# A change to a kernel

A Trainium2 kernel in Tile for eight cores. Each change is traced through the code before it is run; then its result is given, and at the end why.

## The inputs

From the reference program:

~~~python
kernel_name = 'mk_hybrid_d1_jaxref_r8_39ab5f'
~~~

The reference program's inputs, by name, type and shape, before any split over the cores:

~~~text
L0_attn_a_content: bfloat16 [4, 1024, 128]
L0_attn_a_Wq: bfloat16 [128, 128]
L0_attn_a_Wk: bfloat16 [128, 128]
L0_attn_a_Wv: bfloat16 [128, 128]
L0_attn_b_w_qkv: bfloat16 [384, 128]
L0_attn_b_w_out: bfloat16 [128, 128]
L0_attn_b_b_out: bfloat16 [128]
L0_ffn_router_w: bfloat16 [128, 8]
L0_ffn_expert_bias: bfloat16 [8]
L0_ffn_w1: bfloat16 [8, 128, 128]
L0_ffn_w2: bfloat16 [8, 128, 128]
L0_ffn_w3: bfloat16 [8, 128, 128]
L0_ffn_sw1: bfloat16 [128, 128]
L0_ffn_sw2: bfloat16 [128, 128]
L0_ffn_sw3: bfloat16 [128, 128]
~~~

## The kernel

This version passes the check below. Lines that stand in the diff are not repeated here, as marked.

~~~python
import math
import numpy as np
import concourse.bass as bass
import concourse.tile as tile
from concourse import mybir
F32 = mybir.dt.float32
BF16 = mybir.dt.bfloat16
I32 = mybir.dt.int32
U32 = mybir.dt.uint32
ALU = mybir.AluOpType
AF = mybir.ActivationFunctionType
AX = mybir.AxisListType
P = 128
H = 16
HD = 8
NE = 8
EPS = 1e-5
SCALE = HD ** -0.5
GROUPS = [list(range(8))]
def input_shard_spec():
    return {}
def _rope_table():
    inv = (1.0 / 10000.0 ** (np.arange(0, HD, 2, dtype=np.float32) / np.float32(HD))).astype(np.float32)
    t = np.arange(1024, dtype=np.float32)
    fr = t[:, None] * inv[None, :]
    c = np.cos(fr).T.astype(np.float32)
    s = np.sin(fr).T.astype(np.float32)
    cc = np.tile(np.concatenate([c, c], axis=0), (H, 1))
    ss = np.tile(np.concatenate([s, s], axis=0), (H, 1))
    return np.ascontiguousarray(np.stack([cc, ss], axis=1).reshape(P, 2, 2, 512).astype(np.float32))
def kernel(tc, ins, outs):
    nc = tc.nc
    out = outs[0]
    x_in = ins["L0_attn_a_content"].rearrange("b (h n) d -> b h n d", h=2)
    rtab = nc.inline_tensor(_rope_table())
    htab = nc.inline_tensor(np.repeat((np.arange(8) % 2).astype(np.float32), P).reshape(8, P, 1))
    pid = nc.sync.partition_id()
    batch, half = pid // 2, pid % 2
    vpid = nc.vector.partition_id()
    from contextlib import ExitStack
# ... lines 41 to 47 stand in the diff
        def mps(shape, dt=F32):
# ... lines 49 to 54 stand in the diff
        hmask = cp.tile([P, H, P], BF16, name="hmask")
        iota_e = cp.tile([P, NE], F32, name="iota_e")
        nc.gpsimd.memset(ones[:], 1.0)
        nc.gpsimd.affine_select(out=ident[:], in_=ones[:], pattern=[[-1, P]], compare_op=ALU.is_equal, fill=0.0, base=0, channel_multiplier=1)
# ... lines 59 to 71 stand in the diff
        wq_raw = cp.tile([P, 4, P], BF16, name="wq_raw")
        nc.sync.dma_start(out=wq_raw[:, 0:3, :], in_=ins["L0_attn_b_w_qkv"].rearrange("(b e) d -> e b d", e=P))
        nc.sync.dma_start(out=wq_raw[:, 3, :], in_=ins["L0_attn_b_w_out"][:, :])
# ... lines 75 to 81 stand in the diff
        nc.gpsimd.dma_start(out=bout[:], in_=ins["L0_attn_b_b_out"].rearrange("(o e) -> o e", o=1).broadcast_to([P, P]))
        w1 = cp.tile([P, 9, P], BF16, name="w1")
        w3 = cp.tile([P, 9, P], BF16, name="w3")
        w2 = cp.tile([P, 9, P], BF16, name="w2")
# ... lines 86 to 92 stand in the diff
        def rsqrt(mv, n):
            v = wk.tile([P, n], F32, name="rs_v", tag=f"rs_v{n}")
            y = wk.tile([P, n], F32, name="rs_y", tag=f"rs_y{n}")
            t = wk.tile([P, n], F32, name="rs_t", tag=f"rs_t{n}")
            nc.vector.tensor_scalar(out=v[:], in0=mv[:, :, 1], scalar1=EPS, scalar2=None, op0=ALU.add)
            nc.vector.tensor_scalar(out=y[:].bitcast(I32), in0=v[:].bitcast(I32), scalar1=1, scalar2=None, op0=ALU.logical_shift_right)
            nc.vector.tensor_scalar(out=y[:].bitcast(I32), in0=y[:].bitcast(I32), scalar1=-1.0, scalar2=float(0x5F3759DF), op0=ALU.mult, op1=ALU.add)
            for _ in range(2):
                nc.vector.tensor_tensor(out=t[:], in0=y[:], in1=y[:], op=ALU.mult)
# ... lines 102 to 214 stand in the diff
                                    in0=y[:, :, :, 0:HD].rearrange("p q h d -> p (q h) d"),
                                    in1=rc[:].rearrange("p q h o -> p (q h) o").broadcast_to([P, n * H, HD]), op=ALU.mult)
# ... lines 217 to 231 stand in the diff
            g = wk.tile([P, n, NE], BF16, name="g", tag="g")
            mx = wk.tile([P, n], F32, name="mx", tag="mx")
            ex = wk.tile([P, n, NE], F32, name="ex", tag="ex")
            sm = wk.tile([P, n], F32, name="sm", tag="sm")
            sel = wk.tile([P, n, NE], F32, name="sel", tag="sel")
            t8 = wk.tile([P, n, 8], F32, name="t8", tag="t8")
            i8 = wk.tile([P, n, 8], U32, name="i8", tag="i8")
# ... lines 239 to 379 stand in the diff
                cc.wait_inc(recv, 16, acquire=[every2[c][:]])
# ... lines 381 to 387 stand in the diff
~~~

## The check

Each version is built for the chip and then run in the instruction-level simulator with its race detector on. The run must end, and the outputs must be finite and agree with the reference within bounds. A version can fail by a data race, a semaphore race, a deadlock, NaN or inf, wrong values, a read of memory that it has not written, or a refusal by the build. The simulator fills memory that was never written with NaN and refuses most reads of bytes that still belong to an earlier tile. Tile gives a tile its slot at its first write; tiles of one tag take their slots in the order in which the code first writes them, while other ready work may be reordered; a deadlock over slots is found when the kernel is built. The race detector takes semaphore waits and drains, with what follows from them, as order. Queue order serves between TensorE's matmuls and transposes, except in the row-tile case below; on another engine it does not order a compute instruction's write after an earlier compute instruction's read, whatever the distance. It also counts as data races, when nothing orders them, two engines on one PSUM bank and 32-partition quadrant, reads included; two matmuls from different row tiles of one tiling mode into one bank and quadrant; and two Pool instructions in which different Q7 cores both read or both write the same 16 partitions, the cores being counted from each operand's start partition. A wait on an engine's compute instruction covers its earlier compute instructions. Most reads of SBUF or PSUM bytes last written under another tensor's name are refused, padding included.

## Change 1, to the kernel above

~~~diff
--- before.py
+++ after.py
@@ -41,7 +41,7 @@
     with ExitStack() as st:
         cp = st.enter_context(tc.sbuf_pool(name="cp", bufs=1))
         wk = st.enter_context(tc.sbuf_pool(name="wk", bufs=2))
-        pp = st.enter_context(tc.sbuf_pool(name="pp", bufs=6))
+        pp = st.enter_context(tc.sbuf_pool(name="pp", bufs=8))
         psS = st.enter_context(tc.psum_pool(name="psS", bufs=2))
         psY = st.enter_context(tc.psum_pool(name="psY", bufs=1))
         psH = st.enter_context(tc.psum_pool(name="psH", bufs=3))
@@ -49,6 +49,7 @@
             return psH.tile(shape, dt, name="hps", tag="hps")
         def hps(shape, dt=F32):
             return psH.tile(shape, dt, name="hps", tag="hps")
+        st.enter_context(tc.manual_schedule())
         ones = cp.tile([P, P], BF16, name="ones")
         ident = cp.tile([P, P], BF16, name="ident")
         identf = cp.tile([P, P], F32, name="identf")
@@ -59,13 +60,13 @@
         hone = cp.tile([P, H, 1], BF16, name="hone")
         nc.gpsimd.affine_select(out=hone[:], in_=ones[:, 0:H].rearrange("p (h o) -> p h o", o=1), pattern=[[-HD, H], [0, 1]], compare_op=ALU.is_ge, fill=0.0, base=0, channel_multiplier=1)
         nc.gpsimd.affine_select(out=hmask[:], in_=hone[:].broadcast_to([P, H, P]), pattern=[[HD, H], [0, P]], compare_op=ALU.is_ge, fill=0.0, base=HD - 1, channel_multiplier=-1)
-        nc.gpsimd.tensor_copy(out=identf[:], in_=ident[:])
         nc.gpsimd.iota(iota_e[:], pattern=[[1, NE]], base=0, channel_multiplier=0, allow_small_or_imprecise_dtypes=True)
         xn = cp.tile([P, 8, P], BF16, name="xn")
         wa = cp.tile([P, 3, P], BF16, name="wa")
         for j, n in ((1, "Wk"), (0, "Wq"), (2, "Wv")):
             nc.scalar.dma_start(out=wa[:, j, :], in_=ins["L0_attn_a_" + n][:, :])
-        nc.sync.dma_start(out=xn[:, 0:4, :], in_=x_in[bass.ds(batch, 1), bass.ds(half, 1), :, :].rearrange("o q (b p) d -> p (o q b) d", p=P))
+        for b in (0, 2):
+            nc.sync.dma_start(out=xn[:, b:b + 2, :], in_=x_in[bass.ds(batch, 1), bass.ds(half, 1), b * P:(b + 2) * P, :].rearrange("o q (b p) d -> p (o q b) d", p=P))
         nc.sync.dma_start(out=xn[:, 4:8, :], in_=x_in[bass.ds(batch, 1), bass.ds(1 - half, 1), :, :].rearrange("o q (b p) d -> p (o q b) d", p=P))
         flag = cp.tile([P, 1], F32, name="flag")
         nc.sync.dma_start(out=flag[:], in_=htab[bass.ds(pid, 1), :, :].rearrange("o p f -> (o p) f"))
@@ -75,7 +76,6 @@
         rw = cp.tile([P, NE], BF16, name="rw")
         nc.sync.dma_start(out=rw[:], in_=ins["L0_ffn_router_w"][:, :])
         rwf = cp.tile([P, NE], F32, name="rwf")
-        nc.gpsimd.tensor_copy(out=rwf[:], in_=rw[:])
         ebias = cp.tile([P, NE], F32, name="ebias")
         nc.gpsimd.dma_start(out=ebias[:], in_=ins["L0_ffn_expert_bias"].rearrange("(o e) -> o e", o=1).broadcast_to([P, NE]))
         bout = cp.tile([P, P], F32, name="bout")
@@ -86,7 +86,6 @@
         for t, r, sh in ((w1, "L0_ffn_w1", "L0_ffn_sw1"), (w3, "L0_ffn_w3", "L0_ffn_sw3"), (w2, "L0_ffn_w2", "L0_ffn_sw2")):
             nc.sync.dma_start(out=t[:, 8, :], in_=ins[sh][:, :])
             nc.sync.dma_start(out=t[:, 0:8, :], in_=ins[r].rearrange("e d h -> d e h"))
-        nc.gpsimd.tensor_scalar(out=w2[:], in0=w2[:], scalar1=0.5, scalar2=None, op0=ALU.mult)
         rope = cp.tile([P, 2, 2, 512], F32, name="rope")
         nc.sync.dma_start(out=rope[:, :, 0, :], in_=rtab[:, :, bass.ds(half, 1), :].rearrange("p a o t -> p a (o t)"))
         nc.sync.dma_start(out=rope[:, :, 1, :], in_=rtab[:, :, bass.ds(1 - half, 1), :].rearrange("p a o t -> p a (o t)"))
@@ -102,113 +101,117 @@
                 nc.vector.scalar_tensor_tensor(out=t[:], in0=t[:], scalar=-0.5, in1=v[:], op0=ALU.mult, op1=ALU.mult)
                 nc.vector.scalar_tensor_tensor(out=y[:], in0=t[:], scalar=1.5, in1=y[:], op0=ALU.add, op1=ALU.mult)
             return y
+        def bn(x, mv, b):
+            st6 = wk.tile([P, 6], F32, name="st6", tag="st6", bufs=4)
+            nc.vector.bn_stats(out=st6[:], in_=x)
+            nc.vector.bn_aggr(out=mv[:, b, :], in_=st6[:])
         def ln_stats(x, n):
-            st6 = wk.tile([P, n, 6], F32, name="st6", tag=f"st6_{n}")
             mv = wk.tile([P, n, 2], F32, name="mv", tag=f"mv_{n}")
             for b in range(n):
-                nc.vector.bn_stats(out=st6[:, b, :], in_=x[:, b, :])
-                nc.vector.bn_aggr(out=mv[:, b, :], in_=st6[:, b, :])
+                bn(x[:, b, :], mv, b)
             return mv, rsqrt(mv, n)
         def normalize(dst, x, mv, r, b):
             nc.vector.tensor_scalar(out=dst, in0=x, scalar1=mv[:, b, 0:1], scalar2=r[:, b:b + 1], op0=ALU.subtract, op1=ALU.mult)
-        def q_masks(qsb, n, name, step=H):
-            qm = cp.tile([P, H, n * P], BF16, name=name)
-            for h0 in range(0, H, step):
-                hs = slice(h0, h0 + step)
-                for b in range(n):
-                    nc.vector.tensor_tensor(out=qm[:, hs, b * P:(b + 1) * P],
-                                            in0=qsb[:, b * P:(b + 1) * P].rearrange("p (o t) -> p o t", o=1).broadcast_to([P, step, P]),
-                                            in1=hmask[:, hs, :], op=ALU.mult)
-            return qm
+        def q_masks(qm, qsb, n, h0, step):
+            hs = slice(h0, h0 + step)
+            for b in range(n):
+                nc.vector.tensor_tensor(out=qm[:, hs, b * P:(b + 1) * P],
+                                        in0=qsb[:, b * P:(b + 1) * P].rearrange("p (o t) -> p o t", o=1).broadcast_to([P, step, P]),
+                                        in1=hmask[:, hs, :], op=ALU.mult)
         def new_v(name, n):
             v = cp.tile([P, n, H, HD + 1], BF16, name=name)
             nc.gpsimd.memset(v[:, :, :, HD:HD + 1], 1.0)
             return v
-        def transposed(dst, x, mv, r, n, cp_eng):
-            pt = mps([P, n, P], BF16)
-            for b in range(n):
-                xl = wk.tile([P, P], BF16, name="xl", tag="xl", bufs=4)
+        def normalized(x, mv, r, n):
+            res = []
+            for b in range(n):
+                xl = wk.tile([P, P], BF16, name="xl", tag="xl", bufs=6)
                 normalize(xl[:], x[:, b, :], mv, r, b)
+                res.append(xl)
+            return res
+        def transposed(dst, xls, eng):
+            pt = mps([P, len(xls), P], BF16)
+            for b, xl in enumerate(xls):
                 nc.tensor.transpose(out=pt[:, b, :], in_=xl[:], identity=ident[:])
-            copy(cp_eng, dst, pt[:].rearrange("p b t -> p (b t)"))
+            copy(eng, dst, pt[:].rearrange("p b t -> p (b t)"))
         def copy(eng, o, i):
             if eng == "act":
                 nc.scalar.activation(out=o, in_=i, func=AF.Copy)
             else:
                 nc.vector.tensor_copy(out=o, in_=i)
-        xaT = [cp.tile([P, 2 * P], BF16, name=f"xaT{c}") for c in range(4)]
-        ka = [cp.tile([P, 2 * P], BF16, name=f"ka{c}") for c in range(4)]
-        va = [new_v(f"va{c}", 2) for c in range(4)]
-        qa = []
-        for c in range(4):
-            xs = xn[:, 2 * c:2 * c + 2, :]
-            ce = "act" if c == 0 else "dve"
-            mv, r = ln_stats(xs, 2)
-            transposed(xaT[c][:], xs, mv, r, 2, ce)
-            pq = hps([P, 2, 2 * P])
-            nc.tensor.matmul(out=pq[:, 0, :], lhsT=wa[:, 1, :], rhs=xaT[c][:], start=True, stop=True)
-            if c < 2:
-                nc.tensor.matmul(out=pq[:, 1, :], lhsT=wa[:, 0, :], rhs=xaT[c][:], start=True, stop=True, skip_group_check=True)
-                qsb = wk.tile([P, 2 * P], BF16, name="qsb", tag="qsb")
-                nc.vector.tensor_copy(out=qsb[:], in_=pq[:, 1, :])
-            copy(ce, ka[c][:], pq[:, 0, :])
-            if c == 0:
-                qa.append(q_masks(qsb, 2, "qma0", step=4))
-            elif c == 1:
-                for b in range(2):
-                    qa.append(q_masks(qsb[:, b * P:(b + 1) * P], 1, f"qma{1 + b}"))
-            pv = hps([P, 2, P])
-            for b2 in range(2):
-                nc.tensor.matmul(out=pv[:, b2, :], lhsT=xaT[c][:, b2 * P:(b2 + 1) * P], rhs=wa[:, 2, :], start=True, stop=True, skip_group_check=True)
-            dst = va[c][:, :, :, 0:HD].rearrange("p b h d -> p (b h) d")
-            src = pv[:].rearrange("p b (h d) -> p (b h) d", h=H)
-            if c < 2:
-                nc.vector.tensor_copy(out=dst, in_=src)
-            else:
-                nc.vector.tensor_scalar(out=dst, in0=src, scalar1=flag[:, 0:1], scalar2=None, op0=ALU.mult)
+        CHK = [(0, 2), (2, 1), (3, 1)]
+        running = []
+        pending = []
+        now = [0]
+        last_done = [-9]
+        def advance(item):
+            try:
+                item[1] = next(item[0]) or 1
+            except StopIteration:
+                running.remove(item)
+        def start(gen):
+            item = [gen, 0]
+            running.append(item)
+            advance(item)
+        def tick():
+            now[0] += 1
+            while pending and pending[0][0] <= now[0]:
+                pending.pop(0)[1]()
+            for item in list(running):
+                item[1] -= 1
+                if item[1] <= 0:
+                    advance(item)
+        def drain(gen=None):
+            while any(gen is None or i[0] is gen for i in running):
+                for item in list(running):
+                    advance(item)
         class YBank:
             def __init__(self, n):
-                self.t = psY.tile([P, n, H, HD + 1], F32, name="y", tag="y")
-                self.first = True
+                self.n, self.t, self.first = n, None, True
             def mm(self, o, l, r):
-                nc.tensor.matmul(out=o, lhsT=l, rhs=r, start=self.first, stop=False, skip_group_check=True)
+                if self.t is None:
+                    self.t = psY.tile([P, self.n, H, HD + 1], F32, name="y", tag="y")
+                b, h, d = o
+                nc.tensor.matmul(out=self.t[:, b, h, d], lhsT=l, rhs=r, start=self.first, stop=False, skip_group_check=True)
                 self.first = False
-        pending = []
-        def flush(keep=0):
-            while len(pending) > keep:
-                pending.pop(0)()
-        def attention(yb, y0, qm, n, keys, g0=None):
+        def attention(yb, y0, qm, n, keys, g0=None, opens=False, done=None, before=None):
             nq = n * P
             U = 1024 // nq
-            y = yb.t
+            every_d, ones_d, v_d = slice(0, HD + 1), slice(HD, HD + 1), slice(0, HD)
             def values(pt, pd, V, kblk, h0):
                 for u in range(U):
                     h = h0 + u
                     for qb in range(n):
                         l = pt[:, u, qb * P:(qb + 1) * P]
                         if g0 is None or kblk is None or kblk < g0 + qb:
-                            yb.mm(y[:, y0 + qb, h, :], l, V[:, h, :])
+                            yb.mm((y0 + qb, h, every_d), l, V[:, h, :])
                         else:
-                            yb.mm(y[:, y0 + qb, h, HD:HD + 1], l, V[:, h, HD:HD + 1])
+                            yb.mm((y0 + qb, h, ones_d), l, V[:, h, HD:HD + 1])
                             if kblk == g0 + qb:
-                                yb.mm(y[:, y0 + qb, h, 0:HD], pd[:, u, :], V[:, h, 0:HD])
-            for kT, V, kblk in keys:
-                for h0 in range(0, H, U):
-                    s = psS.tile([P, U, nq], F32, name="s", tag="s")
-                    for u in range(U):
-                        nc.tensor.matmul(out=s[:, u, :], lhsT=kT, rhs=qm[:, h0 + u, :], start=True, stop=True, skip_group_check=True)
-                    pt = pp.tile([P, U, nq], BF16, name="pt", tag="pt")
-                    nc.scalar.activation(out=pt[:], in_=s[:], func=AF.Exp, scale=SCALE)
-                    pd = None
-                    if g0 is not None and kblk is not None and g0 <= kblk < g0 + n:
-                        pd = pp.tile([P, U, P], BF16, name="pd", tag="pd", bufs=3)
-                        q0 = (kblk - g0) * P
-                        nc.gpsimd.affine_select(out=pd[:], in_=pt[:, :, q0:q0 + P], pattern=[[0, U], [1, P]], compare_op=ALU.is_ge,
-                                                fill=0.0, base=0, channel_multiplier=-1)
-                    pending.append(lambda a=(pt, pd, V, kblk, h0): values(*a))
-                    flush(2)
+                                yb.mm((y0 + qb, h, v_d), pd[:, u, :], V[:, h, 0:HD])
+            tiles = [(k, h0) for k in keys for h0 in range(0, H, U)]
+            for i, ((kT, V, kblk), h0) in enumerate(tiles):
+                if before:
+                    before(i)
+                s = psS.tile([P, U, nq], F32, name="s", tag="s")
+                for u in range(U):
+                    nc.tensor.matmul(out=s[:, u, :], lhsT=kT(), rhs=qm()[:, h0 + u, :], start=True, stop=True, skip_group_check=True)
+                pt = pp.tile([P, U, nq], BF16, name="pt", tag="pt")
+                nc.scalar.activation(out=pt[:], in_=s[:], func=AF.Exp, scale=SCALE)
+                pd = None
+                if g0 is not None and kblk is not None and g0 <= kblk < g0 + n:
+                    pd = pp.tile([P, U, P], BF16, name="pd", tag="pd", bufs=4)
+                    q0 = (kblk - g0) * P
+                    nc.gpsimd.affine_select(out=pd[:], in_=pt[:, :, q0:q0 + P], pattern=[[0, U], [1, P]], compare_op=ALU.is_ge,
+                                            fill=0.0, base=0, channel_multiplier=-1)
+                def emit(a=(pt, pd, V, kblk, h0), last=(i == len(tiles) - 1)):
+                    values(a[0], a[1], a[2](), a[3], a[4])
+                    if last and done:
+                        start(done)
+                        last_done[0] = now[0]
+                pending.append([max(now[0] + 3, last_done[0] + 2 if opens and i == 0 else 0), emit])
+                tick()
         def attn_norm(y, n, dst):
-            flush()
             rc = wk.tile([P, n, H, 1], F32, name="rc", tag=f"rc{n}")
             nc.vector.reciprocal(out=rc[:], in_=y[:, :, :, HD:HD + 1])
             nc.vector.tensor_tensor(out=dst.rearrange("p q (h d) -> p (q h) d", h=H),
@@ -217,15 +220,18 @@
         def ffn(x, xo, n, tail=False):
             nq = n * P
             mv, r = ln_stats(x, n)
+            xf = wk.tile([P, n, P], F32, name="xf", tag="xf")
+            for b in range(n):
+                normalize(xf[:, b, :], x[:, b, :], mv, r, b)
+            yield 3 + n
             pt = mps([P, n, P])
             for b in range(n):
-                xf = wk.tile([P, P], F32, name="xf", tag="xf", bufs=4)
-                normalize(xf[:], x[:, b, :], mv, r, b)
-                nc.tensor.transpose(out=pt[:, b, :], in_=xf[:], identity=identf[:])
+                nc.tensor.transpose(out=pt[:, b, :], in_=xf[:, b, :], identity=identf[:])
             xTf = wk.tile([P, n, P], F32, name="xTf", tag="xTf")
             xTh = wk.tile([P, nq], BF16, name="xTh", tag="xTh")
+            nc.vector.tensor_copy(out=xTf[:], in_=pt[:])
             copy("act" if tail else "dve", xTh[:], pt[:].rearrange("p b t -> p (b t)"))
-            nc.vector.tensor_copy(out=xTf[:], in_=pt[:])
+            yield 2
             pl = mps([P, n, NE])
             for b in range(n):
                 nc.tensor.matmul(out=pl[:, b, :], lhsT=xTf[:, b, :], rhs=rwf[:], start=True, stop=True, skip_group_check=True)
@@ -239,141 +245,260 @@
             eq = wk.tile([P, n, 2, NE], F32, name="eq", tag="eq")
             mk = wk.tile([P, n, NE], F32, name="mk", tag="mk")
             nc.vector.tensor_reduce(out=mx[:], in_=pl[:], axis=AX.X, op=ALU.max, negate=True)
-            for b in range(n):
-                nc.scalar.activation(out=ex[:, b, :], in_=pl[:, b, :], func=AF.Exp, bias=mx[:, b:b + 1], accum_out=sm[:, b:b + 1])
-            nc.vector.reciprocal(out=sm[:], in_=sm[:])
-            for b in range(n):
-                nc.vector.scalar_tensor_tensor(out=sel[:, b, :], in0=ex[:, b, :], scalar=sm[:, b:b + 1], in1=ebias[:], op0=ALU.mult, op1=ALU.add)
-            for b in range(n):
-                nc.vector.max(out=t8[:, b, :], in_=sel[:, b, :])
-            for b in range(n):
-                nc.vector.max_index(out=i8[:, b, :], in_max=t8[:, b, :], in_values=sel[:, b, :])
-            for b in range(n):
-                nc.vector.tensor_scalar(out=ex[:, b, :], in0=ex[:, b, :], scalar1=sm[:, b:b + 1], scalar2=None, op0=ALU.mult)
-            for b in range(n):
-                nc.vector.tensor_tensor(out=eq[:, b, :, :], in0=i8[:, b, 0:2].rearrange("p (k o) -> p k o", o=1).broadcast_to([P, 2, NE]),
-                                        in1=iota_e[:].rearrange("p (o e) -> p o e", o=1).broadcast_to([P, 2, NE]), op=ALU.is_equal)
-            nc.vector.tensor_tensor(out=mk[:], in0=eq[:, :, 0, :], in1=eq[:, :, 1, :], op=ALU.add)
-            nc.vector.tensor_tensor(out=g[:], in0=ex[:], in1=mk[:], op=ALU.mult)
+            def router():
+                for b in range(n):
+                    nc.scalar.activation(out=ex[:, b, :], in_=pl[:, b, :], func=AF.Exp, bias=mx[:, b:b + 1], accum_out=sm[:, b:b + 1])
+                nc.vector.reciprocal(out=sm[:], in_=sm[:])
+                for b in range(n):
+                    nc.vector.scalar_tensor_tensor(out=sel[:, b, :], in0=ex[:, b, :], scalar=sm[:, b:b + 1], in1=ebias[:], op0=ALU.mult, op1=ALU.add)
+            def top2():
+                for b in range(n):
+                    nc.vector.max(out=t8[:, b, :], in_=sel[:, b, :])
+                for b in range(n):
+                    nc.vector.tensor_scalar(out=ex[:, b, :], in0=ex[:, b, :], scalar1=sm[:, b:b + 1], scalar2=None, op0=ALU.mult)
+                for b in range(n):
+                    nc.vector.max_index(out=i8[:, b, :], in_max=t8[:, b, :], in_values=sel[:, b, :])
+            def gates():
+                for b in range(n):
+                    nc.vector.tensor_tensor(out=eq[:, b, :, :], in0=i8[:, b, 0:2].rearrange("p (k o) -> p k o", o=1).broadcast_to([P, 2, NE]),
+                                            in1=iota_e[:].rearrange("p (o e) -> p o e", o=1).broadcast_to([P, 2, NE]), op=ALU.is_equal)
+                nc.vector.tensor_tensor(out=mk[:], in0=eq[:, :, 0, :], in1=eq[:, :, 1, :], op=ALU.add)
+                nc.vector.tensor_tensor(out=g[:], in0=ex[:], in1=mk[:], op=ALU.mult)
             hh = wk.tile([P, 9, nq], BF16, name="hh", tag="hh")
-            def hidden(i, ne, h1, h3):
+            EG = 4 // n
+            groups = [list(range(i, i + EG)) for i in range(0, 8, EG)] + [[8]]
+            h1, h3, tha = {}, {}, {}
+            def up(w, es):
+                t = hps([P, EG, nq])
+                for k, e in enumerate(es):
+                    nc.tensor.matmul(out=t[:, k, :], lhsT=w[:, e, :], rhs=xTh[:], start=True, stop=True, skip_group_check=True)
+                return t
+            def up1(i):
+                if i == len(groups) - 1:
+                    t = hps([P, 2, nq])
+                    for j, w in ((0, w1), (1, w3)):
+                        nc.tensor.matmul(out=t[:, j, :], lhsT=w[:, 8, :], rhs=xTh[:], start=True, stop=True, skip_group_check=True)
+                    h1[i], h3[i] = t[:, 0:1, :], t[:, 1:2, :]
+                else:
+                    h1[i] = up(w1, groups[i])[:]
+                ne = len(groups[i])
                 th = wk.tile([P, ne, nq], F32, name="th", tag="th", bufs=3)
-                nc.scalar.activation(out=th[:], in_=h1, func=AF.Tanh, scale=0.5)
-                a = wk.tile([P, ne, nq], F32, name="a", tag="a", bufs=3)
-                nc.vector.scalar_tensor_tensor(out=a[:], in0=th[:], scalar=1.0, in1=h1, op0=ALU.add, op1=ALU.mult)
-                nc.vector.tensor_tensor(out=hh[:, i:i + ne, :], in0=a[:], in1=h3, op=ALU.mult)
-            def up(o, w, e):
-                nc.tensor.matmul(out=o, lhsT=w[:, e, :], rhs=xTh[:], start=True, stop=True, skip_group_check=True)
-            EG = 4 // n
-            for i in range(0, 8, EG):
-                ph = [hps([P, EG, nq]) for _ in range(2)]
-                for j, w in ((0, w1), (1, w3)):
-                    for k in range(EG):
-                        up(ph[j][:, k, :], w, i + k)
-                hidden(i, EG, ph[0][:], ph[1][:])
-            ph = hps([P, 2, nq])
-            up(ph[:, 0, :], w1, 8)
-            up(ph[:, 1, :], w3, 8)
-            hidden(8, 1, ph[:, 0:1, :], ph[:, 1:2, :])
-            GE = 4 // n
-            for i in range(0, 8, GE):
-                gp = hps([P, GE, n, P])
-                for k in range(GE):
+                nc.scalar.activation(out=th[:], in_=h1[i], func=AF.Tanh, scale=0.5)
+                tha[i] = th
+            def up3(i):
+                if i not in h3:
+                    h3[i] = up(w3, groups[i])[:]
+            def first(i):
+                a = wk.tile([P, len(groups[i]), nq], F32, name="a", tag="a", bufs=3)
+                nc.vector.scalar_tensor_tensor(out=a[:], in0=tha[i][:], scalar=1.0, in1=h1[i], op0=ALU.add, op1=ALU.mult)
+                tha[i] = a
+            def second(i):
+                e0, ne = groups[i][0], len(groups[i])
+                nc.vector.tensor_tensor(out=hh[:, e0:e0 + ne, :], in0=tha[i][:], in1=h3[i], op=ALU.mult)
+            def gate(i):
+                gp = hps([P, EG, n, P])
+                for k, e in enumerate(groups[i]):
                     for b in range(n):
-                        nc.tensor.matmul(out=gp[:, k, b, :], lhsT=g[:, b, i + k:i + k + 1].broadcast_to([P, P]), rhs=ident[:], start=True, stop=True, skip_group_check=True)
-                hs = hh[:, i:i + GE, :]
+                        nc.tensor.matmul(out=gp[:, k, b, :], lhsT=g[:, b, e:e + 1].broadcast_to([P, P]), rhs=ident[:], start=True, stop=True, skip_group_check=True)
+                hs = hh[:, groups[i][0]:groups[i][0] + EG, :]
                 nc.vector.tensor_tensor(out=hs, in0=hs, in1=gp[:].rearrange("p k b t -> p k (b t)"), op=ALU.mult)
+            up1(0)
+            up3(0)
+            router()
+            first(0)
+            top2()
+            second(0)
+            gates()
+            yield 2
+            if n == 1:
+                up1(1)
+                up3(1)
+                first(1)
+                second(1)
+                yield 1
+                up1(2)
+                first(2)
+                second(2)
+                yield 2
+                gate(0)
+                gate(1)
+                yield 3
+            else:
+                up1(1)
+                up3(1)
+                up1(2)
+                first(1)
+                second(1)
+                first(2)
+                yield 4
+                up3(2)
+                second(2)
+                up1(3)
+                up3(3)
+                first(3)
+                second(3)
+                yield 4
+                up1(4)
+                gate(0)
+                gate(1)
+                first(4)
+                second(4)
+                yield 3
+                gate(2)
+                gate(3)
+                yield 3
             py = mps([P, n, P])
             for b in range(n):
                 for i, e in enumerate([8, 0, 1, 2, 3, 4, 5, 6, 7]):
                     nc.tensor.matmul(out=py[:, b, :], lhsT=hh[:, e, b * P:(b + 1) * P], rhs=w2[:, e, :], start=(i == 0), stop=(i == 8), skip_group_check=True)
             nc.vector.tensor_tensor(out=xo[:], in0=py[:], in1=x[:], op=ALU.add)
-        CHK = [(0, 2), (2, 1), (3, 1)]
+        xaT = [cp.tile([P, 2 * P], BF16, name=f"xaT{c}") for c in range(4)]
+        ka = [cp.tile([P, 2 * P], BF16, name=f"ka{c}") for c in range(4)]
+        va = [new_v(f"va{c}", 2) for c in range(4)]
+        qma = [cp.tile([P, H, n * P], BF16, name=f"qma{c}") for c, (b0, n) in enumerate(CHK)]
+        wT = cp.tile([P, 4, P], BF16, name="wT")
+        wrot = cp.tile([P, 2, P], BF16, name="wrot")
+        mv0 = cp.tile([P, 2, 2], F32, name="mv0")
+        mv1 = cp.tile([P, 6, 2], F32, name="mv1")
+        for b in range(2):
+            bn(xn[:, b, :], mv0, b)
+        r0 = rsqrt(mv0, 2)
+        transposed(xaT[0][:], normalized(xn[:, 0:2, :], mv0, r0, 2), "act")
+        def project(c):
+            pk = hps([P, 2, 2 * P])
+            nc.tensor.matmul(out=pk[:, 0, :], lhsT=wa[:, 1, :], rhs=xaT[c][:], start=True, stop=True, skip_group_check=True)
+            if c < 2:
+                nc.tensor.matmul(out=pk[:, 1, :], lhsT=wa[:, 0, :], rhs=xaT[c][:], start=True, stop=True, skip_group_check=True)
+            return pk
+        def values_a(c):
+            pv = hps([P, 2, P])
+            for b2 in range(2):
+                nc.tensor.matmul(out=pv[:, b2, :], lhsT=xaT[c][:, b2 * P:(b2 + 1) * P], rhs=wa[:, 2, :], start=True, stop=True, skip_group_check=True)
+            dst = va[c][:, :, :, 0:HD].rearrange("p b h d -> p (b h) d")
+            src = pv[:].rearrange("p b (h d) -> p (b h) d", h=H)
+            if c < 2:
+                nc.vector.tensor_copy(out=dst, in_=src)
+            else:
+                nc.vector.tensor_scalar(out=dst, in0=src, scalar1=flag[:, 0:1], scalar2=None, op0=ALU.mult)
+        for b in range(2):
+            bn(xn[:, 2 + b, :], mv1, b)
+        pk = project(0)
+        qsb0 = cp.tile([P, 2 * P], BF16, name="qsb0")
+        nc.vector.tensor_copy(out=qsb0[:], in_=pk[:, 1, :])
+        nc.scalar.activation(out=ka[0][:], in_=pk[:, 0, :], func=AF.Copy)
+        def before_a(i):
+            if i < 4:
+                q_masks(qma[0], qsb0, 2, 4 * i, 4)
+        def opening():
+            values_a(0)
+            for b in range(2, 6):
+                bn(xn[:, 2 + b, :], mv1, b)
+            r1 = rsqrt(mv1, 6)
+            xl = normalized(xn[:, 2:4, :], mv1[:, 0:2, :], r1[:, 0:2], 2)
+            yield 4
+            transposed(xaT[1][:], xl, "dve")
+            yield 2
+            pk = project(1)
+            nc.vector.tensor_copy(out=ka[1][:], in_=pk[:, 0, :])
+            qsb = cp.tile([P, 2 * P], BF16, name="qsb1")
+            nc.vector.tensor_copy(out=qsb[:], in_=pk[:, 1, :])
+            values_a(1)
+            for c in (2, 3):
+                xl = normalized(xn[:, 2 * c:2 * c + 2, :], mv1[:, 2 * c - 2:2 * c, :], r1[:, 2 * c - 2:2 * c], 2)
+                yield 2
+                transposed(xaT[c][:], xl, "dve")
+                yield 2
+                pk = project(c)
+                nc.vector.tensor_copy(out=ka[c][:], in_=pk[:, 0, :])
+                values_a(c)
+            for b in range(2):
+                q_masks(qma[1 + b], qsb[:, b * P:(b + 1) * P], 1, 0, 16)
+            nc.gpsimd.tensor_copy(out=identf[:], in_=ident[:])
+            nc.gpsimd.tensor_copy(out=rwf[:], in_=rw[:])
+            nc.gpsimd.tensor_scalar(out=w2[:], in0=w2[:], scalar1=0.5, scalar2=None, op0=ALU.mult)
+            yield 2
+            pw = mps([P, 4, P], BF16)
+            for j in range(4):
+                nc.tensor.transpose(out=pw[:, j, :], in_=wq_raw[:, j, :], identity=ident[:])
+            nc.vector.tensor_copy(out=wT[:], in_=pw[:])
+            for j in range(2):
+                src = wT[:, j, :].rearrange("p (h a i) -> p h a i", h=H, a=2)
+                dst = wrot[:, j, :].rearrange("p (h a i) -> p h a i", h=H, a=2)
+                nc.vector.tensor_scalar(out=dst[:, :, 0, :], in0=src[:, :, 1, :], scalar1=-1.0, scalar2=None, op0=ALU.mult)
+                nc.vector.tensor_copy(out=dst[:, :, 1, :], in_=src[:, :, 0, :])
         x2 = [cp.tile([P, n, P], F32, name=f"x2_{c}") for c, (b0, n) in enumerate(CHK)]
         kb_t = [[cp.tile([P, n * P], BF16, name=f"kb{o}{c}") for c, (b0, n) in enumerate(CHK)] for o in range(2)]
         vb_t = [[new_v(f"vb{o}{c}", n) for c, (b0, n) in enumerate(CHK)] for o in range(2)]
-        qb_t = [None] * 3
+        qmb = [cp.tile([P, H, n * P], BF16, name=f"qmb{c}") for c, (b0, n) in enumerate(CHK)]
         every = [cp.tile([P, 8, n * P], BF16, name=f"every{c}") for c, (b0, n) in enumerate(CHK)]
-        wT = cp.tile([P, 4, P], BF16, name="wT")
-        wrot = cp.tile([P, 2, P], BF16, name="wrot")
-        def proj_b(xT, o, c, b0, n):
+        own_done, all_done = [False] * 3, [False] * 3
+        def rotated(dst, xT, j, o, b0, n):
             nq = n * P
             pos = b0 * P
-            C = rope[:, 0, o, pos:pos + nq]
-            S = rope[:, 1, o, pos:pos + nq]
-            for j in ([1, 0] if o == 0 else [1]):
-                pk = hps([P, 2, nq])
-                nc.tensor.matmul(out=pk[:, 0, :], lhsT=wT[:, j, :], rhs=xT, start=True, stop=True, skip_group_check=True)
-                nc.tensor.matmul(out=pk[:, 1, :], lhsT=wrot[:, j, :], rhs=xT, start=True, stop=True, skip_group_check=True)
-                t1 = wk.tile([P, nq], F32, name="t1", tag="t1")
-                t2 = wk.tile([P, nq], F32, name="t2", tag="t2")
-                nc.vector.tensor_tensor(out=t1[:], in0=pk[:, 0, :], in1=C, op=ALU.mult)
-                nc.vector.tensor_tensor(out=t2[:], in0=pk[:, 1, :], in1=S, op=ALU.mult)
-                if j == 1:
-                    nc.gpsimd.tensor_tensor(out=kb_t[o][c][:], in0=t1[:], in1=t2[:], op=ALU.add)
-                else:
-                    qsb = wk.tile([P, nq], BF16, name="qsb", tag="qsb")
-                    nc.gpsimd.tensor_tensor(out=qsb[:], in0=t1[:], in1=t2[:], op=ALU.add)
-                    qb_t[c] = q_masks(qsb, n, f"qmb{c}", step=8)
+            pk = hps([P, 2, nq])
+            nc.tensor.matmul(out=pk[:, 0, :], lhsT=wT[:, j, :], rhs=xT, start=True, stop=True, skip_group_check=True)
+            nc.tensor.matmul(out=pk[:, 1, :], lhsT=wrot[:, j, :], rhs=xT, start=True, stop=True, skip_group_check=True)
+            t1 = wk.tile([P, nq], F32, name="t1", tag="t1")
+            t2 = wk.tile([P, nq], F32, name="t2", tag="t2")
+            nc.vector.tensor_tensor(out=t1[:], in0=pk[:, 0, :], in1=rope[:, 0, o, pos:pos + nq], op=ALU.mult)
+            nc.vector.tensor_tensor(out=t2[:], in0=pk[:, 1, :], in1=rope[:, 1, o, pos:pos + nq], op=ALU.mult)
+            nc.vector.tensor_tensor(out=dst, in0=t1[:], in1=t2[:], op=ALU.add)
+        def values_b(xT, o, c, n):
             pv = hps([P, n, P])
             for b2 in range(n):
                 nc.tensor.matmul(out=pv[:, b2, :], lhsT=xT[:, b2 * P:(b2 + 1) * P], rhs=wT[:, 2, :], start=True, stop=True, skip_group_check=True)
             nc.vector.tensor_copy(out=vb_t[o][c][:, :, :, 0:HD].rearrange("p b h d -> p (b h) d"), in_=pv[:].rearrange("p b (h d) -> p (b h) d", h=H))
-        keys_a = [(ka[k // 2][:, (k % 2) * P:(k % 2 + 1) * P], va[k // 2][:, k % 2, :, :], k if k < 4 else None) for k in range(8)]
-        for c, (b0, n) in enumerate(CHK):
-            yb = YBank(n)
-            attention(yb, 0, qa[c], n, keys_a, g0=b0)
-            if c == 0:
-                pw = mps([P, 4, P], BF16)
-                for j in range(4):
-                    nc.tensor.transpose(out=pw[:, j, :], in_=wq_raw[:, j, :], identity=ident[:])
-                nc.vector.tensor_copy(out=wT[:], in_=pw[:])
-                for j in range(2):
-                    src = wT[:, j, :].rearrange("p (h a i) -> p h a i", h=H, a=2)
-                    dst = wrot[:, j, :].rearrange("p (h a i) -> p h a i", h=H, a=2)
-                    nc.vector.tensor_scalar(out=dst[:, :, 0, :], in0=src[:, :, 1, :], scalar1=-1.0, scalar2=None, op0=ALU.mult)
-                    nc.vector.tensor_copy(out=dst[:, :, 1, :], in_=src[:, :, 0, :])
+        def behind_a(yb, c):
+            b0, n = CHK[c]
             at = wk.tile([P, n, P], F32, name="at", tag="at")
             attn_norm(yb.t, n, at[:])
             x1 = wk.tile([P, n, P], F32, name="x1", tag="x1")
             nc.vector.tensor_tensor(out=x1[:], in0=at[:], in1=xn[:, b0:b0 + n, :], op=ALU.add)
-            ffn(x1, x2[c], n)
+            yield from ffn(x1, x2[c], n)
             mv, r = ln_stats(x2[c], n)
+            xls = normalized(x2[c], mv, r, n)
+            yield 4
             xbT = cp.tile([P, n * P], BF16, name=f"xbT{c}")
-            transposed(xbT[:], x2[c], mv, r, n, "dve")
+            transposed(xbT[:], xls, "dve")
             with tc.collective(replica_groups=GROUPS, shared_outs=[every[c][:]], sems=1) as cc:
                 (recv,) = cc.sems
                 cc.remote_dma_broadcast_einops(every[c][:], xbT[:], remote_sem=recv, repeat="R p f -> S p R f")
                 cc.wait_inc(recv, 16, acquire=[every[c][:]])
-            proj_b(xbT[:], 0, c, b0, n)
+            yield 2
+            rotated(kb_t[0][c][:], xbT[:], 1, 0, b0, n)
+            qsb = wk.tile([P, n * P], BF16, name="qsb", tag="qsb")
+            rotated(qsb[:], xbT[:], 0, 0, b0, n)
+            values_b(xbT, 0, c, n)
+            yield 2
+            q_masks(qmb[c], qsb, n, 0, 16)
+            own_done[c] = True
+            yield 1
             xoT = cp.tile([P, n * P], BF16, name=f"xoT{c}")
             nc.vector.tensor_copy(out=xoT[:], in_=every[c][:].rearrange("p (a b) t -> p a b t", b=2)[:, bass.ds(vpid // 2, 1), bass.ds(1 - vpid % 2, 1), :].rearrange("p a b t -> p (a b t)"))
-            proj_b(xoT[:], 1, c, b0, n)
+            yield 2
+            rotated(kb_t[1][c][:], xoT[:], 1, 1, b0, n)
+            values_b(xoT, 1, c, n)
+            all_done[c] = True
             nc.gpsimd.tensor_tensor(out=x2[c][:], in0=x2[c][:], in1=bout[:].rearrange("p (o d) -> p o d", o=1).broadcast_to([P, n, P]), op=ALU.add)
         every2 = [cp.tile([P, 8, n, P], BF16, name=f"every2_{c}") for c, (b0, n) in enumerate(CHK)]
-        def keys_b(cs):
-            res = []
-            for c in cs:
-                for o in range(2):
-                    for b in range(CHK[c][1]):
-                        res.append((kb_t[o][c][:, b * P:(b + 1) * P], vb_t[o][c][:, b, :, :], None))
-            return res
-        def finish(y, c):
+        def behind_b(yb, y0, c):
             b0, n = CHK[c]
             at = wk.tile([P, n, P], BF16, name="atb", tag="atb")
-            attn_norm(y, n, at[:])
+            attn_norm(yb.t[:, y0:y0 + n], n, at[:])
+            yield 2
             pt = mps([P, n, P], BF16)
             for b in range(n):
                 nc.tensor.transpose(out=pt[:, b, :], in_=at[:, b, :], identity=ident[:])
             oT = wk.tile([P, n, P], BF16, name="oT", tag="oT")
             nc.vector.tensor_copy(out=oT[:], in_=pt[:])
+            yield 1
             po = mps([P, n, P])
             x3 = wk.tile([P, n, P], F32, name="x3", tag="x3")
             for b in range(n):
                 nc.tensor.matmul(out=po[:, b, :], lhsT=oT[:, b, :], rhs=wT[:, 3, :], start=True, stop=True, skip_group_check=True)
             nc.vector.tensor_tensor(out=x3[:], in0=po[:], in1=x2[c][:], op=ALU.add)
             xo = cp.tile([P, n, P], BF16, name=f"xo{c}")
-            ffn(x3, xo, n, tail=(c == 2))
+            yield from ffn(x3, xo, n, tail=(c == 2))
             with tc.collective(replica_groups=GROUPS, shared_outs=[every2[c][:]], sems=1) as cc:
                 (recv,) = cc.sems
                 cc.remote_dma_broadcast_einops(every2[c][:], xo[:], remote_sem=recv, repeat="R p b f -> S p R b f")
@@ -381,7 +506,42 @@
             rows = out.rearrange("b n d -> (b n) d").rearrange("(r k p) d -> k p r d", r=8, p=P)
             for b in range(n):
                 nc.sync.dma_start(out=rows[b0 + b], in_=every2[c][:, :, b, :])
+        def key_a(k):
+            return (lambda: ka[k // 2][:, (k % 2) * P:(k % 2 + 1) * P], lambda: va[k // 2][:, k % 2, :, :], k if k < 4 else None)
+        def keys_b(c, os=(0, 1)):
+            return [(lambda o=o, b=b: kb_t[o][c][:, b * P:(b + 1) * P], lambda o=o, b=b: vb_t[o][c][:, b, :, :], None)
+                    for o in os for b in range(CHK[c][1])]
+        start(opening())
         for c, (b0, n) in enumerate(CHK):
             yb = YBank(n)
-            attention(yb, 0, qb_t[c], n, keys_b([0, 1, 2]))
-            finish(yb.t, c)
+            order = list(range(8))
+            if c:
+                order.remove(b0)
+                order.insert(0, b0)
+            attention(yb, 0, lambda c=c: qma[c], n, [key_a(k) for k in order], g0=b0, opens=True,
+                      done=behind_a(yb, c), before=before_a if c == 0 else None)
+        def need(flags, c):
+            while not flags[c]:
+                for item in list(running):
+                    advance(item)
+        def part(yb, y0, c, kc, os=(0, 1), **kw):
+            need(own_done, c)
+            for o in os:
+                need(all_done if o else own_done, kc)
+                last = o == os[-1]
+                attention(yb, y0, lambda: qmb[c], CHK[c][1], keys_b(kc, (o,)), opens=kw.get("opens", False) and o == os[0],
+                          done=kw.get("done") if last else None)
+        yb = YBank(3)
+        part(yb, 0, 0, 0, opens=True)
+        part(yb, 0, 0, 1)
+        part(yb, 2, 1, 0)
+        part(yb, 0, 0, 2, done=behind_b(yb, 0, 0))
+        part(yb, 2, 1, 1)
+        part(yb, 2, 1, 2, done=behind_b(yb, 2, 1))
+        yb2 = YBank(1)
+        part(yb2, 0, 2, 0, opens=True)
+        part(yb2, 0, 2, 1)
+        part(yb2, 0, 2, 2, done=behind_b(yb2, 0, 2))
+        while pending:
+            pending.pop(0)[1]()
+        drain()
~~~

### Trace

1. Hunks in order.
- `pp` goes from 6 to 8 slots. `tc.manual_schedule()` is entered, so the written order becomes the schedule.
- The Pool copies of `identf` and `rwf` and the 0.5 scaling of `w2` move into `opening()`. The first `xn` load is split in two.
- `bn`, `normalized`, `q_masks` and `transposed` are reshaped. `xl` gets 6 slots and `st6` gets 4.
- A generator driver appears: `start`, `tick`, `drain`, `pending`, `running`. `YBank` takes its tile at the first matmul.
- `attention` delays the value matmuls. `ffn` becomes a generator with yields.
- Layer a opens through `opening`. `rotated` adds on DVE instead of Pool. `behind_a` and `behind_b` are generators.
- Layer b puts chunks 0 and 1 into one `YBank(3)`, and chunk 2 into `YBank(1)`.

2. PSUM space. `s` is 1024 fp32, 4 KiB or 2 banks, and two slots make 4. The y tile is at most 3·16·9·4 = 1728 bytes, 1 bank. `hps` has three slots of at most 2 KiB, as in `[P, 2, 256]`. The total is 8 banks, which fits. SBUF growth is small: two `pt` slots of 2 KiB, one `pd` slot of 2 KiB, and little tiles.

3. Moved writes: does each first read come after its write? `xn[:, b:b + 2, :]` for b = 0 and 2 covers blocks 0 to 3, taking rows 0:256 and 256:512 of a half. `start(opening())` runs to `yield 4`, writing `va[0]`. Tick 4 then writes `xaT[1]`. Tick 6 writes `ka[1]` and `va[1]`. Ticks 10 and 14 write chunks 2 and 3. Chunk 0 uses 4 tiles per key, so key 2 starts at tile 9, key 4 at 17 and key 6 at 25. Each comes later than its write. `before_a(i)` writes heads 4i to 4i+3 before tile i reads them. `qma[1]` and `qma[2]`, `identf`, `rwf` and `w2` are written at tick 14, and `wT` and `wrot` at 16. Their readers start at tile 33 or after tick 34. This closes.

4. Can a y tile wait for a reader that is written later? `psY` has one slot. Tile t is emitted at tick t+2, and `pending` is FIFO. Chunk 0's last tile, 32, is emitted at tick 34. There `start(done)` runs `attn_norm` at once, before any yield. Tile 33 is the first writer of the next bank and comes at tick 35. The next pairs are 50 and 51, then 66 and 67, then 114 and 115. All reads of the old y precede the new first write, so the slot closes.

5. Accumulation bits. `start=self.first` fires once per bank. The Trainium skill's PSUM page says that such a matmul clears bits over the whole 2 KiB bank in the written quadrants, and that later matmuls without it overwrite where the bit is clear. In chunks 1 and 2 the reordered first key is `kblk == g0`: the ones column comes first, then `pd` for the values. Each column's first matmul therefore overwrites. In `YBank(3)` chunk 1 uses index 2, disjoint columns on the same bank. Its matmuls carry `start=False`, so chunk 0's sums survive. DVE reads `yb.t[:, 0:2]` at tick 106 while later matmuls go to index 2 of the same bank. Tile tracks accesses by bank, so the two engines get a wait.

6. `hps` across yields: does a generator keep one while another takes three? In `ffn` the busiest stretch is `pl`, `h1[0]`, `h3[0]`: three live, with `router()`, `first(0)` and `second(0)` reading them before the yield. With n = 2, `h1[1]`, `h3[1]` and `h1[2]` make three, and `first(2)` precedes `yield 4`. Later, `up3(2)`, `up1(3)`, `up3(3)` make three; `second(2)` precedes `up1(3)`. Gate, `py`, `pk`, `pv` and `pt` tiles are read in the stretch that fills them. None lives over a yield.

7. Two-slot `wk` tags under three generators: can the third first write come before the first tile's last read? Layer a: `behind_a(0)` starts at tick 34 and resumes at 38, 40, 42, 46, 50, 53, 56, where `x1` has its last read. `behind_a(1)` starts at 50, and its `ffn` ends at 63. `behind_a(2)` starts at 66, so its `x1`, `xf` and `hh` follow both. `qsb` lives from tick 62 to 64 for chunk 0, and later for the others. `xl` holds few of its 6.

8. Layer b is tighter. Part tile ranges are 65–80, 81–88, 89–96, 97–104, 105–108, 109–112 and 113–128. `behind_b(0)` starts at 106, writes `x3` at 108, and resumes at 113, 115, 117, 121, 125 and 128. One advance remains, the one that reads `x3`. `behind_b(1)` starts at 114, writes `x3` at 116, and resumes at 120, 122, 124, 125 and 127. One advance remains too. The last `pending` pops start `behind_b(2)`, which stops after `attn_norm`. Round one of `drain` finishes chunks 0 and 1 in list order, and moves chunk 2 to its `oT`. Round two writes the third `x3`. Both older ones are released by then, so this margin closes by one round.

9. `need` loops: could `running` be empty with a flag unset? At 64 ticks `own_done[0]` is set. `all_done[0]` comes at tick 67, and tile 73 needs it. `behind_a(1)` and `behind_a(2)` were started at 50 and 66, before the flags at tiles 81 and 97 are asked for. No endless loop. `pt` is held about three tiles of 8, `pd` about three of 4.

10. Collectives. All eight cores trace the same order, and each broadcast is written before its `wait_inc`. The read of `every[c]` for `xoT` follows the `acquire`. No core waits for a peer's later step. `x2[c]` gets `bout` at the end of `behind_a`, before `behind_b` reads it at tick 108 or later.

11. Engine legality. `rotated` multiplies one PSUM operand by SBUF `rope`, then adds SBUF operands. Pool touches only SBUF. `first` and `second` take one PSUM input each. This closes.

12. No fault was found. The riskiest access is the third `x3` in `drain`, closed by the round-robin order `for item in list(running): advance(item)` with one step left to each older generator. The forecast is that the version passes; what is left is how the manual order treats the collectives, which the code does not show.

Verdict before the run: it passes the check (chance of passing: 82 in 100).

### Result

The version passed the check.

## Why change 1 passed

A near version deadlocked:

~~~text
concourse.bass_interp.DeadlockException: Deadlock detected!
Tile hps_3008 (needed by I-3009, InstMatmult from kernel.py::493) is waiting for a slot of tag 'hps' (without tag= or offset=, a tile's tag is its name) of pool 'psH' (bufs=3); all of that tag's slots are held by hps_2986, hps_3000, hps_3005.
If the tiles on a line above must be live at the same time, raise bufs= for their tag or give some of them another tag.
Core 0, ins I-3011, InstTensorCopy from kernel.py::495 deadlocked waiting for instruction I-3009, InstMatmult from kernel.py::493 to complete in instruction I-3011
[cut]
~~~

From that version to this one:

~~~diff
--- before.py
+++ after.py
@@ -305,6 +305,4 @@
             up1(0)
             up3(0)
-            if not tail:
-                yield 1
             router()
             first(0)
~~~

The easiest place to break is tag `hps` in `psH`, `bufs=3`, which `mps` and `hps` share, under `tc.manual_schedule()`. In that written order, a generator that yields while holding all three slots starves the next one, and its own releases come later in the order.

In `ffn`, after `up1(0)` and `up3(0)`, three tiles are live: `pl`, `h1[0]` and `h3[0]`. What keeps it right is that `router()` (last read of `pl`), `first(0)` and `second(0)` are written before the next `yield 2`. Every other stretch likewise reads its `hps` tiles before yielding, for example `first(2)` before `yield 4`.

The near version differs only by `if not tail: yield 1` right after `up3(0)`. Its message says that `hps_3008` waits while `hps_2986`, `hps_3000` and `hps_3005` hold every slot. Likely these are `pl`, `h1[0]` and `h3[0]` of `behind_b(0)`, whose `ffn` reaches that point at tick 115. In the same tick `behind_b(1)`, later in `running`, asks for its `pt`. The blamed matmul and the copy two lines below it fit the `transpose` and the `oT` copy.

The deciding rule, that a tile waits for a free slot of its tag, comes from the message; the order comes from the code.

On a chip. No chip run of this version is shown, and a pass in the simulator leaves that open.

The trace in hindsight. The forecast was right. Step 6 decided it: it named `pl`, `h1[0]`, `h3[0]` as "three live" and found that "None lives over a yield", which is what the near version breaks. Recounted and holding: `behind_b(0)` writes `x3` at 108 and resumes at 113, 115, 117, 121, 125, 128; `behind_b(1)` writes it at 116 and resumes at 120, 122, 124, 125, 127; parts cover tiles 65 to 128. Step 12 put the third `x3` first; its one-round margin holds, but the near run shows the failure at `hps`. The doubt in step 12 about collectives under the manual order is settled for the simulator by the pass. A tighter `x3` order is not run.

To carry over. When code under a manual schedule is split into interleaved generators, count at every `yield` the live tiles of each shared tag, and check that another generator resumed in the same tick can still get a slot.
